# A change to a kernel

A Trainium2 kernel in Tile for eight cores. Each change is traced through the code before it is run; then its result is given, and at the end why.

## The inputs

From the reference program:

~~~python
kernel_name = 'mk_hybrid_d1_jaxref_r8_6f90a3'
~~~

The reference program's inputs, by name, type and shape, before any split over the cores:

~~~text
L0_attn_a_x: bfloat16 [4, 1024, 128]
L0_attn_a_w_attn: bfloat16 [256, 128]
L0_attn_a_b_attn: bfloat16 [256]
L0_attn_a_w_k2: bfloat16 [128, 128]
L0_attn_a_b_k2: bfloat16 [128]
L0_attn_a_w_proj: bfloat16 [128, 128]
L0_attn_a_b_proj: bfloat16 [128]
L0_attn_b_W_in: bfloat16 [128, 512]
L0_attn_b_conv_w: bfloat16 [256, 1, 4]
L0_attn_b_conv_b: bfloat16 [256]
L0_attn_b_W_x: bfloat16 [256, 96]
L0_attn_b_W_dt: bfloat16 [64, 256]
L0_attn_b_b_dt: bfloat16 [256]
L0_attn_b_A_log: bfloat16 [256, 16]
L0_attn_b_D: bfloat16 [256]
L0_attn_b_W_out: bfloat16 [256, 128]
L0_ffn_sw1: bfloat16 [128, 256]
L0_ffn_sw2: bfloat16 [128, 256]
L0_ffn_sw3: bfloat16 [256, 128]
L0_ffn_ew1: bfloat16 [8, 128, 256]
L0_ffn_ew2: bfloat16 [8, 128, 256]
L0_ffn_ew3: bfloat16 [8, 256, 128]
L0_ffn_rw: bfloat16 [128, 8]
L0_ffn_rb: bfloat16 [8]
~~~

## The kernel

This version passes the check below.

~~~python
import contextlib
import numpy as np
from concourse import mybir, bass
from concourse.libnrt import PhysicalAddress
from concourse.kernels.custom_comms.operand import DstId, remote_transfer
from concourse.kernels.custom_comms.subchip_allgather import plan
A = mybir.ActivationFunctionType
O = mybir.AluOpType
BF, HF, F32, U32 = mybir.dt.bfloat16, mybir.dt.float16, mybir.dt.float32, mybir.dt.uint32
T, D, NCH = 1024, 128, 2
L = T // NCH
LO = L // 2
NT, NO = L // 128, LO // 128
SC = 8.0 ** -0.5
def input_shard_spec():
    return {
        "L0_attn_a_x": (("core_a", "core_b"), None, None),
        "L0_attn_a_w_k2": ("hbm", None),
        "L0_attn_a_b_k2": ("hbm",),
        "L0_attn_b_W_dt": (None, "hbm"),
        "L0_attn_b_b_dt": ("hbm",),
        "L0_attn_b_A_log": ("hbm", None),
        "L0_attn_b_D": ("hbm",),
    }
class K:
    pass
def kernel(tc, ins, outs):
    nc = tc.nc
    V, S, G, PE = nc.vector, nc.scalar, nc.gpsimd, nc.tensor
    i_ = lambda n: ins["L0_" + n]
    k = K()
    with contextlib.ExitStack() as st:
        P = st.enter_context(tc.sbuf_pool(name="sb", bufs=1))
        PS = st.enter_context(tc.psum_pool(name="ps", bufs=1))
        DR = st.enter_context(tc.tile_pool(name="dr", bufs=1, space=bass.MemoryType.DRAM))
        def sb(name, shape, dt=HF, bufs=1):
            return P.tile(shape, dt, tag=name, name=name, bufs=bufs)
        def pt_(tag, bufs, shape=None, dt=F32):
            return PS.tile(shape or [128, 512], dt, tag=tag, name=tag, bufs=bufs)
        def sc():
            return pt_("sc", 2, [128, 2, 512])
        def pv():
            return pt_("pv", 1)
        def ab(c, dt=F32):
            if c:
                return pt_("sc", 2, [128, 2, 512] if dt == F32 else [128, 2, 1024], dt)[:, 0, :]
            return pt_("ab", 2, [128, 512] if dt == F32 else [128, 1024], dt)
        mm = ab
        def acc(c):
            return pv() if c else pt_("acc", 1)
        def exp_table():
            if k.table != "exp":
                S.preload_act_table_set("natural_log_exp_and_others")
                k.table = "exp"
        def silu_table():
            if k.table != "silu":
                S.preload_act_table_set("silu_and_others")
                k.table = "silu"
        k.table = None
        yfull = [sb(f"yfull{c}", [128, 2, 2, LO]) for c in range(NCH)]
        xm = [sb(f"xm{c}", [128, 3 + L]) for c in range(NCH)]
        yrec = [sb(f"yrec{c}", [128, 2, LO]) for c in range(NCH)]
        every = [sb(f"every{c}", [128, 8, NO * D], BF) for c in range(NCH)]
        cc = st.enter_context(tc.collective(
            replica_groups=[list(range(8))],
            shared_outs=[t[:] for t in yfull + xm + yrec + every], sems=4 * NCH))
        def send(slot, src_of, dst_of):
            for arm in tc.SwitchCoreId([mybir.EngineType.Pool], n=128):
                me = plan(2, 0)[arm.pa.phys]
                tr = []
                for d, w in enumerate(me.writes):
                    pa = PhysicalAddress.from_phys(w.dst)
                    tr.append(remote_transfer(
                        dst_ids=[DstId(rid=pa.rid, pnc=pa.pnc)], dma_engine_mask=w.engines,
                        remote_sem=cc.sems[slot].sem, src=src_of(d), dst=dst_of(me.rank)))
                cc.remote_dma_fused(tr)
        pid = nc.sync.partition_id()
        r = pid % 2
        nr = 1 - r
        pida = nc.scalar.partition_id()
        ra = pida % 2
        nra = 1 - ra
        table = np.zeros((128, 128 + 128 + 128 + 8 + 256 + 9), np.float32)
        ii = np.arange(128)
        table[:, 0:128] = np.eye(128)
        for a in range(128):
            for b in range(128):
                if a // 32 == b // 32 and a % 32 < 8 and b % 32 < 8:
                    table[a, 128 + b] = 1.0
                if a < b:
                    table[a, 256 + b] = 1.0
        table[:, 384:392] = np.arange(8)[None]
        for f in range(64):
            h, i = f // 8, f % 8
            table[f, 392 + (h // 4) * 128 + 32 * (h % 4) + i] = 1.0
        table[8::32, 648] = 1.0
        for f in range(64):
            table[f, 649 + f // 8] = 1.0
        vs = np.zeros((256, 64), np.float32)
        for c in range(2):
            for f in range(64):
                vs[c * 128 + 64 * c + f, f] = 1.0
        tabd = nc.inline_tensor(table, name="tabd")
        vsd = nc.inline_tensor(vs, name="vsd")
        xt = sb("xt", [128, 8, D], BF)
        xv = i_("attn_a_x")[0, :, :].rearrange("(n p) d -> p n d", p=128)
        nc.sync.dma_start(out=xt[:, 0:4, :], in_=xv[:, 0:4, :])
        tab = sb("tab", [128, 657], F32)
        nc.scalar.dma_start(out=tab[:], in_=tabd[:, :])
        wnat = sb("wnat", [64, 3, D], BF)
        wa = i_("attn_a_w_attn")
        nc.sync.dma_start(out=wnat[:, 0, :], in_=wa[bass.ds(r * 64, 64), :])
        nc.sync.dma_start(out=wnat[:, 1, :], in_=wa[bass.ds(r * 64 + 128, 64), :])
        nc.scalar.dma_start(out=wnat[:, 2, :], in_=i_("attn_a_w_k2")[:, :])
        bnat = sb("bnat", [64, 3], BF)
        ba = i_("attn_a_b_attn").rearrange("(a b) -> a b", b=1)
        nc.sync.dma_start(out=bnat[:, 0:1], in_=ba[bass.ds(r * 64, 64), :])
        nc.sync.dma_start(out=bnat[:, 1:2], in_=ba[bass.ds(r * 64 + 128, 64), :])
        nc.scalar.dma_start(out=bnat[:, 2:3], in_=i_("attn_a_b_k2").rearrange("(a b) -> a b", b=1)[:, :])
        vsel32 = sb("vsel32", [128, 64], F32)
        nc.scalar.dma_start(out=vsel32[:], in_=vsd[bass.ds(ra * 128, 128), :])
        nc.sync.dma_start(out=xt[:, 4:8, :], in_=xv[:, 4:8, :])
        xo = sb("xo", [128, NCH, NO, D], BF)
        for c in range(NCH):
            nc.scalar.dma_start(out=xo[:, c], in_=i_("attn_a_x")[0, bass.ds(ra * LO + c * L, LO), :].rearrange("(n p) d -> p n d", p=128))
        wpn = sb("wpn", [128, D], BF)
        nc.sync.dma_start(out=wpn[:], in_=i_("attn_a_w_proj")[:, :])
        bpr = sb("bpr", [1, D], BF)
        nc.sync.dma_start(out=bpr[:], in_=i_("attn_a_b_proj").rearrange("(a b) -> a b", a=1)[:, :])
        w1 = sb("w1", [128, 9, 256], BF)
        w2 = sb("w2", [128, 9, 256], BF)
        w3 = sb("w3", [128, 9, 2, D], BF)
        rw = sb("rw", [128, 8], BF)
        rb = sb("rb", [1, 8], BF)
        nc.sync.dma_start(out=rw[:], in_=i_("ffn_rw")[:, :])
        nc.sync.dma_start(out=rb[:], in_=i_("ffn_rb").rearrange("(a b) -> a b", a=1)[:, :])
        nc.sync.dma_start(out=w1[:, 8, :], in_=i_("ffn_sw1")[:, :])
        nc.sync.dma_start(out=w2[:, 8, :], in_=i_("ffn_sw2")[:, :])
        nc.sync.dma_start(out=w3[:, 8], in_=i_("ffn_sw3")[:, :].rearrange("(a p) d -> p a d", p=128))
        nc.sync.dma_start(out=w1[:, 0:8, :], in_=i_("ffn_ew1")[:, :, :].rearrange("e p h -> p e h"))
        nc.sync.dma_start(out=w2[:, 0:8, :], in_=i_("ffn_ew2")[:, :, :].rearrange("e p h -> p e h"))
        for a in range(2):
            nc.sync.dma_start(out=w3[:, 0:8, a, :], in_=i_("ffn_ew3")[:, a * 128:(a + 1) * 128, :].rearrange("e p d -> p e d"))
        winx = sb("winx", [128, 2, D], BF)
        winz = sb("winz", [128, D], BF)
        cwb = sb("cwb", [128, 2, D, 4], BF)
        cb = sb("cb", [128, 2], BF)
        wx = sb("wx", [128, 2, 96], BF)
        wdt = sb("wdt", [64, D], BF)
        bdt = sb("bdt", [1, D], BF)
        alog = sb("alog", [128, 16], BF)
        dcol = sb("dcol", [128, 1], BF)
        wo = sb("wo", [128, 2, D], BF)
        win = i_("attn_b_W_in")
        cw = i_("attn_b_conv_w")[:, :, :].rearrange("c a k -> a c k")
        cbd = i_("attn_b_conv_b").rearrange("(a b) -> a b", b=1)
        for o, rr in enumerate((r, nr)):
            nc.sync.dma_start(out=winx[:, o, :], in_=win[:, bass.ds(rr * 128, 128)])
            nc.sync.dma_start(out=cwb[:, o], in_=cw[:, bass.ds(rr * 128, 128), :].to_broadcast([128, 128, 4]))
            nc.sync.dma_start(out=cb[:, o:o + 1], in_=cbd[bass.ds(rr * 128, 128), :])
            nc.sync.dma_start(out=wx[:, o, :], in_=i_("attn_b_W_x")[bass.ds(rr * 128, 128), :])
        nc.sync.dma_start(out=winz[:], in_=win[:, bass.ds(r * 128 + 256, 128)])
        nc.sync.dma_start(out=wdt[:], in_=i_("attn_b_W_dt")[:, :])
        nc.sync.dma_start(out=bdt[:], in_=i_("attn_b_b_dt").rearrange("(a b) -> a b", a=1)[:, :])
        nc.sync.dma_start(out=alog[:], in_=i_("attn_b_A_log")[:, :])
        nc.sync.dma_start(out=dcol[:], in_=i_("attn_b_D").rearrange("(a b) -> a b", b=1)[:, :])
        nc.sync.dma_start(out=wo[:], in_=i_("attn_b_W_out")[:, :].rearrange("(a p) d -> p a d", p=128))
        idf = tab[:, 0:128]
        blockm = tab[:, 128:256]
        strict = tab[:, 256:384]
        row8 = tab[:, 648:649]
        headsel = tab[0:64, 649:657]
        iota8 = tab[:, 384:392]
        idb = sb("idb", [128, 128], BF)
        idh = sb("idh", [128, 128])
        selb = sb("selb", [64, 256], BF)
        vselh = sb("vselh", [128, 64])
        ones = sb("ones", [1, 512])
        G.memset(ones[:], 1.0)
        nhalf = sb("nhalf", [128, 8], F32)
        G.memset(nhalf[:], -0.5)
        V.tensor_copy(idh[:], idf)
        V.tensor_copy(idb[:], idf)
        V.tensor_copy(selb[:], tab[0:64, 392:648])
        V.tensor_copy(vselh[:], vsel32[:])
        S.preload_act_table_set("exp_and_others")
        def layernorm(xin, n, xout, name):
            stt = sb("stt", [128, 8, 6], F32, 2)
            mv = sb("mv", [128, 8, 2], F32, 2)
            ve = sb("ve", [128, 8], F32, 2)
            for t in range(n):
                V.bn_stats(stt[:, t, :], xin[:, t, :])
                V.bn_aggr(mv[:, t, :], stt[:, t, :])
            G.tensor_scalar(ve[:, 0:n], mv[:, 0:n, 1], 1e-5, None, op0=O.add)
            G.tensor_tensor(ve[:, 0:n], ve[:, 0:n], nhalf[:, 0:n], op=O.pow)
            for t in range(n):
                V.tensor_scalar(xout[:, t, :], xin[:, t, :], mv[:, t, 0:1], ve[:, t:t + 1], op0=O.subtract, op1=O.mult)
        wpad = sb("wpad", [128, 3, 256], BF)
        for m in range(3):
            ps = ab(0)
            PE.matmul(ps[:, 0:256], lhsT=wnat[:, m, :], rhs=selb[:], start=True, stop=True)
            S.copy(wpad[:, m, :], ps[:, 0:256])
        bcol = sb("bcol", [128, 2, 3], F32)
        ps = mm(0)
        for g in range(2):
            PE.matmul(ps[:, 3 * g:3 * g + 3], lhsT=selb[:, g * 128:(g + 1) * 128], rhs=bnat[:], start=(g == 0), stop=(g == 1))
        V.tensor_copy(bcol[:], ps[:, 0:6].rearrange("p (g m) -> p g m", g=2))
        V.tensor_scalar(bcol[:, :, 1], bcol[:, :, 1], row8, None, op0=O.add)
        bt = sb("bt", [128, 2], F32)
        V.tensor_scalar(bt[:], bcol[:, :, 2], 0.01 * SC, None, op0=O.mult)
        xn = sb("xn", [128, 8, D])
        xnT = sb("xnT", [128, T + 1])
        qT = sb("qT", [128, 2, T])
        kT = sb("kT", [128, 2, T])
        qaT = sb("qaT", [128, 2, T])
        kaT = sb("kaT", [128, 2, T])
        katok = sb("katok", [128, 8, 256])
        vaug = sb("vaug", [128, 8, 8, 32])
        vsh = sb("vsh", [128, 8, 64])
        yar = sb("yar", [128, 8, 8, 32])
        eau = sb("eau", [128, 8, 8, 32])
        k.S = None
        def xnorm(hf):
            tl = slice(4 * hf, 4 * hf + 4)
            layernorm(xt[:, tl], 4, xn[:, tl], "a")
            ps = mm(hf, HF)
            for t in range(4):
                PE.transpose(ps[:, t * 128:(t + 1) * 128], xn[:, 4 * hf + t, :], idh[:])
            V.tensor_copy(xnT[:, hf * 512:(hf + 1) * 512], ps[:, 0:512])
        def qkv(hf):
            cs = slice(hf * 512, hf * 512 + 512)
            ps = mm(0)
            for t in range(4):
                PE.matmul(ps[:, t * 64:(t + 1) * 64], lhsT=xnT[:, hf * 512 + t * 128:hf * 512 + t * 128 + 128], rhs=vselh[:], start=(t == 0), stop=(t == 3))
            for g in range(2):
                gs = slice(g * 128, g * 128 + 128)
                p1 = ab(0)
                PE.matmul(p1[:], lhsT=wpad[:, 0, gs], rhs=xnT[:, cs], start=True, stop=True)
                V.tensor_scalar(qT[:, g, cs], p1[:], bcol[:, g, 0:1], None, op0=O.add)
                p1 = ab(0)
                PE.matmul(p1[:], lhsT=wpad[:, 1, gs], rhs=xnT[:, cs], start=True, stop=True)
                S.activation(kT[:, g, cs], p1[:], A.Identity, bias=bcol[:, g, 1:2])
                if g == 0:
                    V.tensor_copy(vaug[:, 4 * hf:4 * hf + 4, :, 0:8], ps[:, 0:256].rearrange("p (t h i) -> p t h i", t=4, h=8))
        def qkv2(hf):
            cs = slice(hf * 512, hf * 512 + 512)
            for g in range(2):
                gs = slice(g * 128, g * 128 + 128)
                V.scalar_tensor_tensor(qaT[:, g, cs], qT[:, g, cs], 0.02, qT[:, g, cs], op0=O.mult, op1=O.min)
                p2 = ab(0)
                PE.matmul(p2[:], lhsT=wpad[:, 2, gs], rhs=xnT[:, cs], start=True, stop=True)
                S.activation(kaT[:, g, cs], p2[:], A.Tanh, bias=bt[:, g:g + 1], scale=0.01 * SC)
                V.tensor_scalar(kaT[:, g, cs], kaT[:, g, cs], 0.5 * SC, 0.5 * SC, op0=O.mult, op1=O.add)
        def vshift(ts):
            ps = mm(0)
            for t in ts:
                o = t * 128 + 1
                PE.matmul(ps[:, (t - ts[0]) * 64:(t - ts[0] + 1) * 64], lhsT=xnT[:, o:o + 128], rhs=vselh[:], start=(t == ts[0]), stop=(t == ts[-1]))
            n = len(ts)
            V.tensor_copy(vsh[:, ts[0]:ts[0] + n, :], ps[:, 0:n * 64].rearrange("p (t f) -> p t f", t=n))
        def katoks(hf):
            for g in range(2):
                ps = mm(0, HF)
                for t in range(4):
                    o = hf * 512 + t * 128
                    PE.transpose(ps[:, t * 128:(t + 1) * 128], kaT[:, g, o:o + 128], idh[:])
                V.tensor_copy(katok[:, 4 * hf:4 * hf + 4, g * 128:(g + 1) * 128], ps[:, 0:512].rearrange("p (t f) -> p t f", t=4))
        class Attn:
            def __init__(self, c):
                self.c, self.kb0 = c, c * NT
                kb0 = self.kb0
                packs = [[(kb, 0)] for kb in range(kb0)] + [[(kb0, 0)], [(kb0 + 1, 1), (kb0 + 3, 3)], [(kb0 + 2, 2)]]
                self.work = [(g, pk) for g in range(2) for pk in packs]
                self.i = 0
                self.pend = []
                self.y = [None, None]
                self.done = [False, False]
            def score(self):
                c = self.c
                g, pk = self.work[self.i]
                self.i += 1
                off, segs = 0, []
                for kb, dq in pk:
                    segs.append((kb, dq, off, L - 128 * dq))
                    off += L - 128 * dq
                pts = []
                for jp in range(2):
                    s_ = sc()
                    pt = sb("pt", [128, 2, 512], BF, 6)
                    for kb, dq, o, w in segs:
                        for jj in range(2):
                            j = 2 * jp + jj
                            rows = slice(32 * j, 32 * j + 9)
                            PE.matmul(s_[:, jj, o:o + w], lhsT=kT[rows, g, kb * 128:kb * 128 + 128],
                                      rhs=qT[rows, g, c * L + 128 * dq:c * L + L], start=True, stop=True, tile_position=(32 * j, 0))
                    S.activation(pt[:, :, 0:off], s_[:, :, 0:off], A.Exp, scale=SC)
                    for kb, dq, o, w in segs:
                        if kb >= self.kb0:
                            G.affine_select(out=pt[:, :, o:o + 128], in_=pt[:, :, o:o + 128], pattern=[[0, 2], [1, 128]],
                                            compare_op=O.is_ge, fill=0.0, base=0, channel_multiplier=-1)
                    pts.append(pt)
                self.pend.append((g, pts, segs))
            def pvmm(self):
                g, pts, segs = self.pend.pop(0)
                first = self.y[g] is None
                if first:
                    self.y[g] = pv()
                for kb, dq, o, w in segs:
                    for j in range(4):
                        PE.matmul(self.y[g][32 * j:32 * j + 32, 128 * dq:512], lhsT=vaug[:, kb, 4 * g + j, :], rhs=pts[j // 2][:, j % 2, o:o + w],
                                  start=first, stop=(kb == self.kb0 + 2), tile_position=(0, 32 * j))
                    first = False
                if segs[0][0] == self.kb0 + 2:
                    self.finish(g)
            def step(self, n=1):
                exp_table()
                for _ in range(n):
                    if self.i < len(self.work):
                        self.score()
                        if len(self.pend) > 1:
                            self.pvmm()
                    elif self.pend:
                        self.pvmm()
            def finish(self, g):
                kb0 = self.kb0
                ysb = sb("ysb", [128, 512], F32, 2)
                V.tensor_copy(ysb[:], self.y[g][:])
                ytp = mm(self.c)
                for t in range(NT):
                    PE.transpose(ytp[:, t * 128:(t + 1) * 128], ysb[:, t * 128:(t + 1) * 128], idf)
                rec = sb("rec", [128, NT, 4], F32, 2)
                yt4 = ytp[:].rearrange("p (t j i) -> p t j i", t=NT, j=4)
                V.reciprocal(rec[:], yt4[:, :, :, 8])
                tsl = slice(kb0, kb0 + NT)
                for t in range(NT):
                    V.tensor_tensor(yar[:, kb0 + t, 4 * g:4 * g + 4, 0:8], yt4[:, t, :, 0:8], rec[:, t, :].unsqueeze(2).to_broadcast([128, 4, 8]), op=O.mult)
                V.tensor_tensor(eau[:, tsl, 4 * g:4 * g + 4, 0:8], vsh[:, tsl].rearrange("p t (h i) -> p t h i", h=8)[:, :, 4 * g:4 * g + 4],
                                yar[:, tsl, 4 * g:4 * g + 4, 0:8], op=O.subtract)
        def ma_scores(c, tp):
            ma = sb("ma", [128, 4, 4, 128], HF, 2)
            for jp in range(2):
                s_ = [ab(0), ab(0)] if c == 0 else None
                if c:
                    s2 = sc()
                    s_ = [s2[:, 0, :], s2[:, 1, :]]
                for tt in range(2):
                    t = c * NT + 2 * tp + tt
                    ts = slice(t * 128, t * 128 + 128)
                    for g in range(2):
                        for jj in range(2):
                            j = 2 * jp + jj
                            rows = slice(32 * j, 32 * j + 8)
                            PE.matmul(s_[jj][:, tt * 256 + g * 128:tt * 256 + g * 128 + 128], lhsT=kaT[rows, g, ts], rhs=qaT[rows, g, ts],
                                      start=True, stop=True, tile_position=(32 * j, 0))
                if c:
                    V.tensor_tensor(ma[:, 2 * jp:2 * jp + 2].rearrange("p j a q -> p (j a) q"), s2[:].rearrange("p j (a q) -> p (j a) q", q=128), strict.unsqueeze(1).to_broadcast([128, 8, 128]), op=O.mult)
                else:
                    for jj in range(2):
                        V.tensor_tensor(ma[:, 2 * jp + jj], s_[jj][:].rearrange("p (a q) -> p a q", q=128), strict.unsqueeze(1).to_broadcast([128, 4, 128]), op=O.mult)
            return ma
        def ma_out(c, tp, ma, ysend):
            yT = pv()
            for tt in range(2):
                t = c * NT + 2 * tp + tt
                ts = slice(t * 128, t * 128 + 128)
                sn = None
                if t < 7:
                    sp = mm(c)
                    for g in range(2):
                        so = sp[:, g * 128:g * 128 + 128]
                        PE.matmul(so, lhsT=katok[:, t, g * 128:g * 128 + 128], rhs=eau[:, t, 4 * g:4 * g + 4, :].rearrange("p j i -> p (j i)"), start=(g == 0), stop=(g == 1 and k.S is None))
                        if k.S is not None:
                            PE.matmul(so, lhsT=idh[:], rhs=k.S[:, g, :], start=False, stop=(g == 1))
                    sn = sb("Sst", [128, 2, 128], HF, 3)
                    V.tensor_tensor(sn[:], sp[:, 0:256].rearrange("p (g f) -> p g f", g=2), blockm.unsqueeze(1).to_broadcast([128, 2, 128]), op=O.mult)
                for g in range(2):
                    yo = yT[:, g * 256 + tt * 128:g * 256 + tt * 128 + 128]
                    PE.matmul(yo, lhsT=yar[:, t, 4 * g:4 * g + 4, :].rearrange("p j i -> p (j i)"), rhs=idh[:], start=(tt == 0 and g == 0), stop=False)
                    if k.S is not None:
                        PE.matmul(yo, lhsT=k.S[:, g, :], rhs=qaT[:, g, ts], start=False, stop=False)
                    for j in range(4):
                        PE.matmul(yo[32 * j:32 * j + 32], lhsT=eau[:, t, 4 * g + j, :], rhs=ma[:, j, tt * 2 + g, :], start=False, stop=(tt == 1 and g == 1), tile_position=(0, 32 * j))
                if sn is not None:
                    k.S = sn
            half, pos = (2 * tp) // NO, (2 * tp) % NO
            V.tensor_copy(ysend[:, half, :, pos * 128:pos * 128 + 256], yT[:].rearrange("p (g t) -> p g t", g=2))
        def ma_all(c, mid=None):
            ysend = sb("ysend", [128, 2, 2, LO], HF, 2)
            for tp in range(NT // 2):
                ma_out(c, tp, ma_scores(c, tp), ysend)
                if mid:
                    mid()
            send(c, lambda d: ysend[:, d], lambda s: yfull[c][:, s])
        x1 = [sb(f"x1_{c}", [128, NO, D], F32) for c in range(NCH)]
        x2 = [sb(f"x2_{c}", [128, NO, D], F32) for c in range(NCH)]
        x3 = [sb(f"x3_{c}", [128, NO, D], F32) for c in range(NCH)]
        wpp = sb("wpp", [128, 4, 128], BF)
        bprh = sb("bprh", [1, D], BF)
        def proj(c):
            cc.wait_inc(cc.sems[c], 16, acquire=[yfull[c][:]])
            ps = mm(c)
            for t in range(NO):
                o = ps[:, t * 128:(t + 1) * 128]
                PE.matmul(o, lhsT=ones[:, 0:128], rhs=bprh[:], start=(t == 0), stop=False)
                for s in range(2):
                    for g in range(2):
                        PE.matmul(o, lhsT=yfull[c][:, s, g, t * 128:(t + 1) * 128], rhs=wpp[:, 2 * s + g, :], start=False, stop=(t == NO - 1 and s == 1 and g == 1))
            V.tensor_tensor(x1[c][:].rearrange("p t d -> p (t d)"), ps[:, 0:LO], xo[:, c].rearrange("p t d -> p (t d)"), op=O.add)
        def ffn_head(c, xin):
            f = K()
            f.c, f.xin = c, xin
            xf = sb("xf", [128, NO, D], HF, 2)
            layernorm(xin, NO, xf, "f")
            ps = mm(c, HF)
            for t in range(NO):
                PE.transpose(ps[:, t * 128:(t + 1) * 128], xf[:, t, :], idh[:])
            xT = f.xT = sb("xT", [128, LO], HF, 2)
            V.tensor_copy(xT[:], ps[:, 0:LO])
            lg = mm(c)
            for t in range(NO):
                o = lg[:, t * 8:t * 8 + 8]
                PE.matmul(o, lhsT=xT[:, t * 128:(t + 1) * 128], rhs=rw[:], start=(t == 0), stop=False)
                PE.matmul(o, lhsT=ones[:, 0:128], rhs=rb[:], start=False, stop=(t == NO - 1))
            lgs = sb("lgs", [128, NO, 8], F32, 2)
            mx = sb("mx", [128, NO, 8], F32, 2)
            mi = sb("mi", [128, NO, 8], U32, 2)
            mf = sb("mf", [128, NO, 2], F32, 2)
            gd = sb("gd", [128, NO], F32, 2)
            gw = sb("gw", [128, NO, 2], F32, 2)
            g1 = sb("g1", [128, NO, 8], F32, 2)
            g2 = sb("g2", [128, NO, 8], F32, 2)
            gt = f.gt = sb("gt", [128, NO, 8], HF, 2)
            V.tensor_copy(lgs[:], lg[:, 0:NO * 8].rearrange("p (t e) -> p t e", t=NO))
            for t in range(NO):
                V.max(mx[:, t, :], lgs[:, t, :])
                V.max_index(mi[:, t, :], mx[:, t, :], lgs[:, t, :])
            V.tensor_copy(mf[:], mi[:, :, 0:2])
            V.tensor_tensor(gd[:], mx[:, :, 0], mx[:, :, 1], op=O.subtract)
            silu_table()
            S.activation(gd[:], gd[:], A.Tanh, scale=0.5)
            V.tensor_scalar(gw[:, :, 0], gd[:], 0.5, 0.5, op0=O.mult, op1=O.add)
            V.tensor_scalar(gw[:, :, 1], gd[:], -0.5, 0.5, op0=O.mult, op1=O.add)
            for t in range(NO):
                V.tensor_scalar(g1[:, t, :], iota8, mf[:, t, 0:1], gw[:, t, 0:1], op0=O.is_equal, op1=O.mult)
                V.tensor_scalar(g2[:, t, :], iota8, mf[:, t, 1:2], gw[:, t, 1:2], op0=O.is_equal, op1=O.mult)
            V.tensor_tensor(gt[:], g1[:], g2[:], op=O.add)
            return f
        def ffn_body(f, xout, mid=None):
            c, xT, gt = f.c, f.xT, f.gt
            xg = sb("xg", [128, 8, LO], HF, 1)
            da = acc(c)
            pend = []
            silu_table()
            def down(last):
                e, h, hh = pend.pop(0)
                for t in range(NO):
                    PE.matmul(da[:, t * 128:(t + 1) * 128], lhsT=hh[:, t * 128:(t + 1) * 128], rhs=w3[:, e, h, :],
                              start=(e == 8 and h == 0 and t == 0), stop=(last and t == NO - 1))
            for e in [8] + list(range(8)):
                if e % 2 == 0 and e < 8:
                    s_ = ab(c)
                    for e4 in range(2):
                        for t in range(NO):
                            o = e4 * LO + t * 128
                            PE.matmul(s_[:, o:o + 128], lhsT=gt[:, t, e + e4:e + e4 + 1].to_broadcast([128, 128]), rhs=idh[:],
                                      start=(e4 == 0 and t == 0), stop=(e4 == 1 and t == NO - 1))
                    V.tensor_tensor(xg[:, e:e + 2, :], s_[:, 0:2 * LO].rearrange("p (b c) -> p b c", b=2), xT[:].unsqueeze(1).to_broadcast([128, 2, LO]), op=O.mult)
                xr = xT[:] if e == 8 else xg[:, e, :]
                for h in range(2):
                    s_ = ab(c)
                    PE.matmul(s_[:, 0:LO], lhsT=w1[:, e, h * 128:(h + 1) * 128], rhs=xT[:], start=True, stop=True)
                    PE.matmul(s_[:, 256:256 + LO], lhsT=w2[:, e, h * 128:(h + 1) * 128], rhs=xr, start=True, stop=True)
                    sl = sb("sl", [128, LO], HF, 4)
                    S.activation(sl[:], s_[:, 0:LO], A.Silu)
                    hh = sb("hh", [128, LO], HF, 4)
                    V.tensor_tensor(hh[:], sl[:], s_[:, 256:256 + LO], op=O.mult)
                    pend.append((e, h, hh))
                    if len(pend) > 2:
                        down(False)
                if mid:
                    mid()
            while pend:
                down(len(pend) == 1)
            V.tensor_tensor(xout[:].rearrange("p t d -> p (t d)"), da[:, 0:LO], f.xin[:].rearrange("p t d -> p (t d)"), op=O.add)
        wk = sb("wk", [128, 2, 4, D])
        cbf = sb("cbf", [128, 2], F32)
        na = sb("na", [128, 16], F32)
        dd = sb("dd", [128, 128])
        dcf = sb("dcf", [128, 1], F32)
        k.h = None
        def late_consts():
            wpz = sb("wpz", [128, 4, 4, 32], BF)
            G.memset(wpz[:], 0.0)
            G.tensor_copy(wpz[:, :, :, 0:8], wpn[:].rearrange("p (s j i) -> p s j i", s=4, j=4))
            ps = mm(0, BF)
            for s in range(4):
                PE.transpose(ps[:, s * 128:(s + 1) * 128], wpz[:, s].rearrange("p j i -> p (j i)"), idb[:])
            V.tensor_copy(wpp[:].rearrange("p s d -> p (s d)"), ps[:, 0:512])
            bpr2 = sb("bpr2", [1, D], F32)
            G.tensor_scalar(bpr2[:], bpr[:], 2.0, None, op0=O.mult)
            G.tensor_copy(bprh[:], bpr2[:])
            G.memset(xm[0][:, 0:3], 0.0)
            S.activation(na[:], alog[:], A.Exp)
            G.tensor_scalar(na[:], na[:], -1.0, None, op0=O.mult)
            for o in range(2):
                for q in range(4):
                    G.tensor_tensor(wk[:, o, q, :], winx[:, o, :], cwb[:, o, :, q], op=O.mult)
            G.tensor_copy(cbf[:], cb[:])
            G.tensor_copy(dcf[:], dcol[:])
            G.tensor_scalar(dd[:], idf, dcf[:, 0:1], None, op0=O.mult)
        def mamba_in(c):
            xf = sb("xf2", [128, NO, D], HF, 2)
            layernorm(x2[c], NO, xf, "m")
            ps = mm(c, HF)
            for t in range(NO):
                PE.transpose(ps[:, t * 128:(t + 1) * 128], xf[:, t, :], idh[:])
            xT = sb("xT2", [128, LO], HF, 2)
            V.tensor_copy(xT[:], ps[:, 0:LO])
            send(NCH + c, lambda d: xT[:], lambda s: xm[c][:, 3 + s * LO:3 + (s + 1) * LO])
        class Mamba:
            def __init__(self, c):
                self.c = c
            def head(self):
                c = self.c
                cc.wait_inc(cc.sems[NCH + c], 16, acquire=[xm[c][:]])
                if c:
                    V.tensor_copy(xm[c][:, 0:3], xm[c - 1][:, L:L + 3])
                silu_table()
                xc = self.xc = sb("xc", [128, 2, 512], HF, 2)
                for o in range(2):
                    s_ = ab(c)
                    for q in range(4):
                        PE.matmul(s_[:], lhsT=wk[:, o, q, :], rhs=xm[c][:, q:q + L], start=(q == 0), stop=(q == 3))
                    S.activation(xc[:, o, :], s_[:], A.Silu, bias=cbf[:, o:o + 1])
                zp = ab(c)
                PE.matmul(zp[:], lhsT=winz[:], rhs=xm[c][:, 3:3 + L], start=True, stop=True)
                self.zs = sb("zs", [128, 512], HF, 2)
                S.activation(self.zs[:], zp[:], A.Silu)
                xd = mm(c)
                for o in range(2):
                    PE.matmul(xd[0:96, :], lhsT=wx[:, o, :], rhs=xc[:, o, :], start=(o == 0), stop=(o == 1))
                xds = self.xds = sb("xds", [96, 512], HF, 2)
                V.tensor_copy(xds[:], xd[0:96, :])
                scr = DR.tile([32, 512], HF, tag=f"scr{c}", name=f"scr{c}")
                nc.sync.dma_start(out=scr[:, :], in_=xds[64:96, :])
                self.bcs = []
                for q in range(4):
                    bc = sb("bc", [128, 2, 4, 512], HF, 2)
                    for w in range(2):
                        nc.sync.dma_start(out=bc[:, w], in_=scr[16 * w + 4 * q:16 * w + 4 * q + 4, :].unsqueeze(0).to_broadcast([128, 4, 512]))
                    self.bcs.append(bc)
            def softplus(self):
                c, xc, xds = self.c, self.xc, self.xds
                dl = ab(c)
                PE.matmul(dl[:], lhsT=bdt[:], rhs=ones[:], start=True, stop=False)
                PE.matmul(dl[:], lhsT=wdt[:], rhs=xds[0:64, :], start=False, stop=True)
                t1 = sb("t1", [128, 512], F32)
                self.delta = delta = sb("delta", [128, 512], F32, 2)
                S.activation(t1[:], dl[:], A.Abs)
                exp_table()
                S.activation(t1[:], t1[:], A.Exp, scale=-1.0)
                S.activation(t1[:], t1[:], A.Ln, bias=1.0)
                V.scalar_tensor_tensor(delta[:], dl[:], 0.0, t1[:], op0=O.max, op1=O.add)
                self.u = sb("u", [128, 512], HF, 2)
                V.tensor_tensor(self.u[:], delta[:], xc[:, 0, :], op=O.mult)
                self.yp = acc(c)
                PE.matmul(self.yp[:], lhsT=dd[:], rhs=xc[:, 0, :], start=True, stop=False)
                self.hn = sb("hn", [128, 16], HF, 2)
            def quad(self, q, mid=None):
                exp_table()
                dA = sb("dA", [128, 4, 512], HF, 2)
                bb = sb("bb", [128, 4, 512], HF, 2)
                hs = sb("hs", [128, 4, 512], HF, 2)
                hc = sb("hc", [128, 4, 512], HF, 2)
                for n in range(4):
                    S.activation(dA[:, n, :], self.delta[:], A.Exp, scale=na[:, 4 * q + n:4 * q + n + 1])
                    if mid:
                        mid()
                for p in range(2):
                    G.tensor_tensor(bb[:, 2 * p:2 * p + 2], self.bcs[q][:, 0, 2 * p:2 * p + 2], self.u[:].unsqueeze(1).to_broadcast([128, 2, 512]), op=O.mult)
                for n in range(4):
                    V.tensor_tensor_scan(hs[:, n, :], dA[:, n, :], bb[:, n, :], 0.0 if k.h is None else k.h[:, 4 * q + n:4 * q + n + 1], O.mult, O.add)
                V.tensor_tensor(hc[:], hs[:], self.bcs[q][:, 1], op=O.mult)
                V.tensor_copy(self.hn[:, 4 * q:4 * q + 4], hs[:, :, 511])
                for n in range(4):
                    PE.matmul(self.yp[:], lhsT=idh[:], rhs=hc[:, n, :], start=False, stop=(q == 3 and n == 3))
            def tail(self):
                k.h = self.hn
                c = self.c
                ym = sb("ym", [128, 512], HF, 2)
                V.tensor_tensor(ym[:], self.yp[:], self.zs[:], op=O.mult)
                send(2 * NCH + c, lambda d: ym[:, d * LO:(d + 1) * LO], lambda s: yrec[c][:, s])
        def mamba_out(c):
            cc.wait_inc(cc.sems[2 * NCH + c], 16, acquire=[yrec[c][:]])
            ps = mm(c)
            for t in range(NO):
                for s in range(2):
                    PE.matmul(ps[:, t * 128:(t + 1) * 128], lhsT=yrec[c][:, s, t * 128:(t + 1) * 128], rhs=wo[:, s, :], start=(t == 0 and s == 0), stop=(t == NO - 1 and s == 1))
            V.tensor_tensor(x3[c][:].rearrange("p t d -> p (t d)"), ps[:, 0:LO], x2[c][:].rearrange("p t d -> p (t d)"), op=O.add)
        ov = outs[0][:, :, :].rearrange("b (c n p) d -> c p b n d", c=NCH, p=128)
        x4s = [sb(f"x4_{c}", [128, NO, D], BF) for c in range(NCH)]
        def bcast(c):
            cc.remote_dma_broadcast_einops(every[c][:], x4s[c][:].rearrange("p t d -> p (t d)"), remote_sem=cc.sems[3 * NCH + c], repeat="R p f -> S p R f")
        def store(c):
            cc.wait_inc(cc.sems[3 * NCH + c], 16, acquire=[every[c][:]])
            ev = every[c][:].rearrange("p (b r) (t d) -> p b (r t) d", b=4, t=NO)
            for b in range(4):
                (nc.sync if b % 2 else nc.scalar).dma_start(out=ov[c, :, b], in_=ev[:, b])
        with tc.manual_schedule(engines={mybir.EngineType.Activation}):
            G.memset(xnT[:, T:T + 1], 0.0)
            xnorm(0)
            G.memset(vaug[:], 0.0)
            G.memset(vaug[:, :, :, 8:9], 1.0)
            qkv(0)
            a0 = Attn(0)
            a0.step(1)
            xnorm(1)
            G.memset(yar[:], 0.0)
            qkv2(0)
            a0.step(2)
            G.memset(eau[:], 0.0)
            vshift([0, 1, 2, 3])
            katoks(0)
            a0.step(2)
            qkv(1)
            a0.step(4)
            late_consts()
            qkv2(1)
            a1 = Attn(1)
            a1.step(1)
            ma_all(0, lambda: a1.step(2))
            proj(0)
            a1.step(2)
            vshift([4, 5, 6, 7])
            katoks(1)
            f0 = ffn_head(0, x1[0])
            ffn_body(f0, x2[0])
            mamba_in(0)
            a1.step(20)
            m0 = Mamba(0)
            m0.head()
            m0.softplus()
            ma_all(1)
            m0.quad(0)
            m0.quad(1)
            proj(1)
            f1 = ffn_head(1, x1[1])
            ffn_body(f1, x2[1])
            mamba_in(1)
            m0.quad(2)
            m0.quad(3)
            m0.tail()
            mamba_out(0)
            f20 = ffn_head(0, x3[0])
            m1 = Mamba(1)
            m1.head()
            ffn_body(f20, x4s[0])
            m1.softplus()
            for q in range(4):
                m1.quad(q)
            bcast(0)
            store(0)
            m1.tail()
            mamba_out(1)
            f21 = ffn_head(1, x3[1])
            ffn_body(f21, x4s[1])
            bcast(1)
            store(1)
~~~

## The check

Each version is built for the chip and then run in the instruction-level simulator with its race detector on. The run must end, and the outputs must be finite and agree with the reference within bounds. A version can fail by a data race, a semaphore race, a deadlock, NaN or inf, wrong values, a read of memory that it has not written, or a refusal by the build. The simulator fills memory that was never written with NaN and refuses most reads of bytes that still belong to an earlier tile. Tile gives a tile its slot at its first write; tiles of one tag take their slots in the order in which the code first writes them, while other ready work may be reordered; a deadlock over slots is found when the kernel is built.

## Change 1, to the kernel above

~~~diff
--- before.py
+++ after.py
@@ -56,7 +56,7 @@
             if k.table != "silu":
                 S.preload_act_table_set("silu_and_others")
                 k.table = "silu"
-        k.table = None
+        k.table = "exp"
         yfull = [sb(f"yfull{c}", [128, 2, 2, LO]) for c in range(NCH)]
         xm = [sb(f"xm{c}", [128, 3 + L]) for c in range(NCH)]
         yrec = [sb(f"yrec{c}", [128, 2, LO]) for c in range(NCH)]
@@ -286,7 +286,7 @@
                 pts = []
                 for jp in range(2):
                     s_ = sc()
-                    pt = sb("pt", [128, 2, 512], BF, 6)
+                    pt = sb("pt", [128, 2, 512], BF, 5)
                     for kb, dq, o, w in segs:
                         for jj in range(2):
                             j = 2 * jp + jj
@@ -337,7 +337,7 @@
                 V.tensor_tensor(eau[:, tsl, 4 * g:4 * g + 4, 0:8], vsh[:, tsl].rearrange("p t (h i) -> p t h i", h=8)[:, :, 4 * g:4 * g + 4],
                                 yar[:, tsl, 4 * g:4 * g + 4, 0:8], op=O.subtract)
         def ma_scores(c, tp):
-            ma = sb("ma", [128, 4, 4, 128], HF, 2)
+            ma = sb("ma", [128, 4, 4, 128], HF, 1)
             for jp in range(2):
                 s_ = [ab(0), ab(0)] if c == 0 else None
                 if c:
@@ -385,7 +385,7 @@
             half, pos = (2 * tp) // NO, (2 * tp) % NO
             V.tensor_copy(ysend[:, half, :, pos * 128:pos * 128 + 256], yT[:].rearrange("p (g t) -> p g t", g=2))
         def ma_all(c, mid=None):
-            ysend = sb("ysend", [128, 2, 2, LO], HF, 2)
+            ysend = sb("ysend", [128, 2, 2, LO], HF, 1)
             for tp in range(NT // 2):
                 ma_out(c, tp, ma_scores(c, tp), ysend)
                 if mid:
@@ -397,7 +397,7 @@
         wpp = sb("wpp", [128, 4, 128], BF)
         bprh = sb("bprh", [1, D], BF)
         def proj(c):
-            cc.wait_inc(cc.sems[c], 16, acquire=[yfull[c][:]])
+            cc.wait_inc(cc.sems[c], 16, acquire=[yfull[c][:]], expected_ns=2500)
             ps = mm(c)
             for t in range(NO):
                 o = ps[:, t * 128:(t + 1) * 128]
@@ -406,7 +406,7 @@
                     for g in range(2):
                         PE.matmul(o, lhsT=yfull[c][:, s, g, t * 128:(t + 1) * 128], rhs=wpp[:, 2 * s + g, :], start=False, stop=(t == NO - 1 and s == 1 and g == 1))
             V.tensor_tensor(x1[c][:].rearrange("p t d -> p (t d)"), ps[:, 0:LO], xo[:, c].rearrange("p t d -> p (t d)"), op=O.add)
-        def ffn_head(c, xin):
+        def ffn_xT(c, xin):
             f = K()
             f.c, f.xin = c, xin
             xf = sb("xf", [128, NO, D], HF, 2)
@@ -416,6 +416,9 @@
                 PE.transpose(ps[:, t * 128:(t + 1) * 128], xf[:, t, :], idh[:])
             xT = f.xT = sb("xT", [128, LO], HF, 2)
             V.tensor_copy(xT[:], ps[:, 0:LO])
+            return f
+        def ffn_gates(f):
+            c, xT = f.c, f.xT
             lg = mm(c)
             for t in range(NO):
                 o = lg[:, t * 8:t * 8 + 8]
@@ -444,44 +447,59 @@
                 V.tensor_scalar(g1[:, t, :], iota8, mf[:, t, 0:1], gw[:, t, 0:1], op0=O.is_equal, op1=O.mult)
                 V.tensor_scalar(g2[:, t, :], iota8, mf[:, t, 1:2], gw[:, t, 1:2], op0=O.is_equal, op1=O.mult)
             V.tensor_tensor(gt[:], g1[:], g2[:], op=O.add)
-            return f
-        def ffn_body(f, xout, mid=None):
+        EXP = [8] + list(range(8))
+        def ffn_a(f, es):
+            silu_table()
+            if not hasattr(f, "sl"):
+                f.sl = sb("sl", [128, 9, 512], HF, 1)
+            for e in es:
+                s_ = ab(f.c)
+                for h in range(2):
+                    PE.matmul(s_[:, h * LO:(h + 1) * LO], lhsT=w1[:, e, h * 128:(h + 1) * 128], rhs=f.xT[:], start=True, stop=True)
+                S.activation(f.sl[:, e, :], s_[:], A.Silu)
+        def ffn_b(f, xout):
             c, xT, gt = f.c, f.xT, f.gt
             xg = sb("xg", [128, 8, LO], HF, 1)
             da = acc(c)
             pend = []
-            silu_table()
-            def down(last):
-                e, h, hh = pend.pop(0)
-                for t in range(NO):
-                    PE.matmul(da[:, t * 128:(t + 1) * 128], lhsT=hh[:, t * 128:(t + 1) * 128], rhs=w3[:, e, h, :],
-                              start=(e == 8 and h == 0 and t == 0), stop=(last and t == NO - 1))
-            for e in [8] + list(range(8)):
-                if e % 2 == 0 and e < 8:
-                    s_ = ab(c)
-                    for e4 in range(2):
-                        for t in range(NO):
-                            o = e4 * LO + t * 128
-                            PE.matmul(s_[:, o:o + 128], lhsT=gt[:, t, e + e4:e + e4 + 1].to_broadcast([128, 128]), rhs=idh[:],
-                                      start=(e4 == 0 and t == 0), stop=(e4 == 1 and t == NO - 1))
-                    V.tensor_tensor(xg[:, e:e + 2, :], s_[:, 0:2 * LO].rearrange("p (b c) -> p b c", b=2), xT[:].unsqueeze(1).to_broadcast([128, 2, LO]), op=O.mult)
+            def down():
+                e, hh = pend.pop(0)
+                for h in range(2):
+                    for t in range(NO):
+                        PE.matmul(da[:, t * 128:(t + 1) * 128], lhsT=hh[:, h * LO + t * 128:h * LO + (t + 1) * 128], rhs=w3[:, e, h, :],
+                                  start=(e == 8 and h == 0 and t == 0), stop=(e == 7 and h == 1 and t == NO - 1))
+            def gate(e):
+                s_ = ab(c)
+                for e4 in range(2):
+                    for t in range(NO):
+                        o = e4 * LO + t * 128
+                        PE.matmul(s_[:, o:o + 128], lhsT=gt[:, t, e + e4:e + e4 + 1].to_broadcast([128, 128]), rhs=idh[:],
+                                  start=(e4 == 0 and t == 0), stop=(e4 == 1 and t == NO - 1))
+                V.tensor_tensor(xg[:, e:e + 2, :], s_[:].rearrange("p (b c) -> p b c", b=2), xT[:].unsqueeze(1).to_broadcast([128, 2, LO]), op=O.mult)
+            for e in EXP:
                 xr = xT[:] if e == 8 else xg[:, e, :]
+                s_ = ab(c)
                 for h in range(2):
-                    s_ = ab(c)
-                    PE.matmul(s_[:, 0:LO], lhsT=w1[:, e, h * 128:(h + 1) * 128], rhs=xT[:], start=True, stop=True)
-                    PE.matmul(s_[:, 256:256 + LO], lhsT=w2[:, e, h * 128:(h + 1) * 128], rhs=xr, start=True, stop=True)
-                    sl = sb("sl", [128, LO], HF, 4)
-                    S.activation(sl[:], s_[:, 0:LO], A.Silu)
-                    hh = sb("hh", [128, LO], HF, 4)
-                    V.tensor_tensor(hh[:], sl[:], s_[:, 256:256 + LO], op=O.mult)
-                    pend.append((e, h, hh))
-                    if len(pend) > 2:
-                        down(False)
-                if mid:
-                    mid()
+                    PE.matmul(s_[:, h * LO:(h + 1) * LO], lhsT=w2[:, e, h * 128:(h + 1) * 128], rhs=xr, start=True, stop=True)
+                hh = sb("hh", [128, 512], HF, 3)
+                V.tensor_tensor(hh[:], f.sl[:, e, :], s_[:], op=O.mult)
+                pend.append((e, hh))
+                if e == 8:
+                    gate(0)
+                    gate(2)
+                elif e in (0, 2):
+                    gate(e + 4)
+                if len(pend) > 1:
+                    down()
             while pend:
-                down(len(pend) == 1)
+                down()
             V.tensor_tensor(xout[:].rearrange("p t d -> p (t d)"), da[:, 0:LO], f.xin[:].rearrange("p t d -> p (t d)"), op=O.add)
+        def ffn(c, xin, xout):
+            f = ffn_xT(c, xin)
+            ffn_a(f, [8])
+            ffn_gates(f)
+            ffn_a(f, range(8))
+            ffn_b(f, xout)
         wk = sb("wk", [128, 2, 4, D])
         cbf = sb("cbf", [128, 2], F32)
         na = sb("na", [128, 16], F32)
@@ -522,7 +540,7 @@
                 self.c = c
             def head(self):
                 c = self.c
-                cc.wait_inc(cc.sems[NCH + c], 16, acquire=[xm[c][:]])
+                cc.wait_inc(cc.sems[NCH + c], 16, acquire=[xm[c][:]], expected_ns=2500)
                 if c:
                     V.tensor_copy(xm[c][:, 0:3], xm[c - 1][:, L:L + 3])
                 silu_table()
@@ -556,22 +574,21 @@
                 PE.matmul(dl[:], lhsT=wdt[:], rhs=xds[0:64, :], start=False, stop=True)
                 t1 = sb("t1", [128, 512], F32)
                 self.delta = delta = sb("delta", [128, 512], F32, 2)
+                exp_table()
                 S.activation(t1[:], dl[:], A.Abs)
-                exp_table()
                 S.activation(t1[:], t1[:], A.Exp, scale=-1.0)
                 S.activation(t1[:], t1[:], A.Ln, bias=1.0)
                 V.scalar_tensor_tensor(delta[:], dl[:], 0.0, t1[:], op0=O.max, op1=O.add)
                 self.u = sb("u", [128, 512], HF, 2)
                 V.tensor_tensor(self.u[:], delta[:], xc[:, 0, :], op=O.mult)
-                self.yp = acc(c)
-                PE.matmul(self.yp[:], lhsT=dd[:], rhs=xc[:, 0, :], start=True, stop=False)
+                self.yp, self.hcs = None, []
                 self.hn = sb("hn", [128, 16], HF, 2)
             def quad(self, q, mid=None):
                 exp_table()
                 dA = sb("dA", [128, 4, 512], HF, 2)
                 bb = sb("bb", [128, 4, 512], HF, 2)
                 hs = sb("hs", [128, 4, 512], HF, 2)
-                hc = sb("hc", [128, 4, 512], HF, 2)
+                hc = sb("hc", [128, 4, 512], HF, 3)
                 for n in range(4):
                     S.activation(dA[:, n, :], self.delta[:], A.Exp, scale=na[:, 4 * q + n:4 * q + n + 1])
                     if mid:
@@ -580,10 +597,17 @@
                     G.tensor_tensor(bb[:, 2 * p:2 * p + 2], self.bcs[q][:, 0, 2 * p:2 * p + 2], self.u[:].unsqueeze(1).to_broadcast([128, 2, 512]), op=O.mult)
                 for n in range(4):
                     V.tensor_tensor_scan(hs[:, n, :], dA[:, n, :], bb[:, n, :], 0.0 if k.h is None else k.h[:, 4 * q + n:4 * q + n + 1], O.mult, O.add)
-                V.tensor_tensor(hc[:], hs[:], self.bcs[q][:, 1], op=O.mult)
+                for p in range(2):
+                    e_ = G if (2 * q + p) % 2 else V
+                    e_.tensor_tensor(hc[:, 2 * p:2 * p + 2], hs[:, 2 * p:2 * p + 2], self.bcs[q][:, 1, 2 * p:2 * p + 2], op=O.mult)
                 V.tensor_copy(self.hn[:, 4 * q:4 * q + 4], hs[:, :, 511])
+                self.hcs.append(hc)
+            def ysum(self, q):
+                if self.yp is None:
+                    self.yp = acc(self.c)
+                    PE.matmul(self.yp[:], lhsT=dd[:], rhs=self.xc[:, 0, :], start=True, stop=False)
                 for n in range(4):
-                    PE.matmul(self.yp[:], lhsT=idh[:], rhs=hc[:, n, :], start=False, stop=(q == 3 and n == 3))
+                    PE.matmul(self.yp[:], lhsT=idh[:], rhs=self.hcs[q][:, n, :], start=False, stop=(q == 3 and n == 3))
             def tail(self):
                 k.h = self.hn
                 c = self.c
@@ -591,7 +615,7 @@
                 V.tensor_tensor(ym[:], self.yp[:], self.zs[:], op=O.mult)
                 send(2 * NCH + c, lambda d: ym[:, d * LO:(d + 1) * LO], lambda s: yrec[c][:, s])
         def mamba_out(c):
-            cc.wait_inc(cc.sems[2 * NCH + c], 16, acquire=[yrec[c][:]])
+            cc.wait_inc(cc.sems[2 * NCH + c], 16, acquire=[yrec[c][:]], expected_ns=2500)
             ps = mm(c)
             for t in range(NO):
                 for s in range(2):
@@ -613,56 +637,65 @@
             G.memset(vaug[:, :, :, 8:9], 1.0)
             qkv(0)
             a0 = Attn(0)
+            qkv2(0)
             a0.step(1)
             xnorm(1)
             G.memset(yar[:], 0.0)
-            qkv2(0)
-            a0.step(2)
+            a0.step(1)
             G.memset(eau[:], 0.0)
             vshift([0, 1, 2, 3])
             katoks(0)
-            a0.step(2)
+            a0.step(3)
             qkv(1)
             a0.step(4)
             late_consts()
+            a1 = Attn(1)
+            k.table = "exp0"
+            a1.step(2)
+            ma_all(0, lambda: a1.step(1))
             qkv2(1)
-            a1 = Attn(1)
-            a1.step(1)
-            ma_all(0, lambda: a1.step(2))
-            proj(0)
-            a1.step(2)
             vshift([4, 5, 6, 7])
             katoks(1)
-            f0 = ffn_head(0, x1[0])
-            ffn_body(f0, x2[0])
+            a1.step(3)
+            proj(0)
+            f = ffn_xT(0, x1[0])
+            ffn_a(f, [8])
+            ffn_gates(f)
+            ffn_a(f, range(8))
+            ffn_b(f, x2[0])
+            a1.step(4)
             mamba_in(0)
             a1.step(20)
-            m0 = Mamba(0)
+            m0, m1 = Mamba(0), Mamba(1)
             m0.head()
             m0.softplus()
             ma_all(1)
             m0.quad(0)
             m0.quad(1)
-            proj(1)
-            f1 = ffn_head(1, x1[1])
-            ffn_body(f1, x2[1])
-            mamba_in(1)
+            with tc.high_priority(offset=400):
+                proj(1)
+                ffn(1, x1[1], x2[1])
+                mamba_in(1)
             m0.quad(2)
             m0.quad(3)
+            for q in range(4):
+                m0.ysum(q)
             m0.tail()
-            mamba_out(0)
-            f20 = ffn_head(0, x3[0])
-            m1 = Mamba(1)
             m1.head()
-            ffn_body(f20, x4s[0])
             m1.softplus()
+            m1.quad(0)
+            m1.quad(1)
+            with tc.high_priority(offset=400):
+                mamba_out(0)
+                ffn(0, x3[0], x4s[0])
+                bcast(0)
+            m1.quad(2)
+            m1.quad(3)
             for q in range(4):
-                m1.quad(q)
-            bcast(0)
+                m1.ysum(q)
+            m1.tail()
             store(0)
-            m1.tail()
             mamba_out(1)
-            f21 = ffn_head(1, x3[1])
-            ffn_body(f21, x4s[1])
+            ffn(1, x3[1], x4s[1])
             bcast(1)
             store(1)
~~~

### Trace

1. The diff, hunk by hunk.
- `k.table` starts as "exp", so the first `exp_table()` loads nothing.
- Tag `pt` goes from 6 to 5 slots, `ma` from 2 to 1, `ysend` from 2 to 1.
- The three first waits gain `expected_ns=2500`.
- `ffn_head`/`ffn_body` become `ffn_xT`, `ffn_gates`, `ffn_a`, `ffn_b`. `sl` becomes one [128, 9, 512] tile, and `hh` three [128, 512] tiles.
- `exp_table()` moves ahead of `Abs`.
- `hc` gets 3 slots, half of its multiplies go to GpSimd, and the sum over `hc` moves to `ysum`, which takes `acc` late.
- The main order changes. `qkv2(0)` is earlier. `qkv2(1)` now stands after `ma_all(0)`. `a1.step` runs as 2, 1+1, 3, 4, 20. Two high-priority blocks appear.

2. Tables. `S.preload_act_table_set("exp_and_others")` precedes the first step, and that set holds exp and tanh, as the Trainium skill's page on ScalarE: Activation LUTs states. `k.table = "exp0"` forces the natural-log set at `a1.step(2)`, before any `Ln`. This closes.

3. Space. `sl` grows 2048 to 9216 bytes, `hh` 2048 to 3072, `hc` 8192 to 12288. `pt` gives back 2048, `ma` 4096, `ysend` 2048. The net growth is 4096 bytes per partition, which is small against 28 MiB over 128 partitions. No refusal shows here.

4. `Attn(0)`. With `kb0 = 0` there are 3 packs per group and 6 in all, and 7 steps drain them; 1+1+3+4 = 9 suffice. The third `pvmm`, which calls `finish(0)`, falls in step 4, inside `a0.step(3)`, after `vshift([0, 1, 2, 3])` and both memsets. `vshift` reads `xnT` up to column 512, written by `xnorm(1)` before it. No unwritten read.

5. `Attn(1)` and the single `pv` slot. `kb0 = 4`, so a group has packs [0], [1], [2], [3], [4], [5, 7], [6]: seven. `step` pops a `pvmm` once two packs are pending.
- `a1.step(2)` scores packs 1 and 2 and emits `pvmm` 1, whose `self.y[g] = pv()` takes the only `pv` slot.
- That tile, y0, is last read by `V.tensor_copy(ysb[:], self.y[g][:])` in `finish(0)`, after `pvmm` 7.
- `pvmm` 7 needs the `Exp` of pack 7.

`ma_all(0)` follows, and `yT = pv()` for tp=0 is the next tile of the tag. It cannot be written before packs 3 to 7 have been exponentiated and multiplied.

6. Can packs 3 to 7 proceed while `yT` waits? Packs 3 and 4 come from the two `mid()` calls. Packs 5 to 7 come from `a1.step(3)`, which in code stands after `qkv2(1)`. The block is opened with `tc.manual_schedule(engines={mybir.EngineType.Activation})`, which by its name keeps ACT in the written order; its definition is not printed. PE and VectorE may be reordered. So on ACT the two `A.Tanh` instructions of `qkv2(1)` precede the `Exp` of packs 5, 6 and 7. The question becomes whether those Tanh inputs are independent of `yT`.

7. The Tanh input is `p2 = ab(0)`, tag `ab`, 2 slots. The earlier users of the tag inside `ma_all(0)`, in order, are these:
- `ma_scores(0, 0)`: 2 tiles for jp=0 and 2 for jp=1. They are copied into `ma` number 1, which is free, and are released.
- `ma_out` tp=0: `sp` for t=0 and t=1. These write `Sst` tiles 1 and 2 of 3 and are released, since they do not touch `yT`.
- `ma_scores(0, 1)`, jp=0: `s_ = [ab(0), ab(0)]` takes both slots. Their reader is `V.tensor_tensor(ma[:, 2 * jp + jj], ...)`, the first write of `ma` number 2.

8. Is there a slot for `ma` number 2? The tag now has one, held by `ma` number 1. Its last readers are `PE.matmul(yo[32 * j:32 * j + 32], ..., rhs=ma[:, j, tt * 2 + g, :], ...)` of tp=0, which write `yT`. By step 5 that `yT` has no slot until y0 is released. So both `ab` tiles of jp=0 stay held, and the two of jp=1 and all later `ab` tiles queue behind them. `p2` of `qkv2(1)` is among those, because tiles of a tag are first written in code order.

9. The cycle, closed:
- Exp of pack 5 follows the Tanh of `qkv2(1)` on ACT.
- Tanh needs `p2`, which needs an `ab` slot.
- `ab` is held until `ma` number 2 can be written.
- `ma` number 2 needs `ma` number 1 released, hence the tp=0 `yT` matmuls.
- `yT` needs the `pv` slot of y0.
- y0 needs `pvmm` 5 to 7, which need the Exps of packs 5 to 7.

Nothing on this ring depends on timing; priority cannot help either.

10. Does the original order have the same ring? There `qkv2(1)` precedes `ma_all(0)`, and steps 1+2+2+2 = 7 put the Exp of pack 7 on ACT with nothing from `ma_all(0)` ahead of it. Only tp=1 waited on y0, and `ma` had two slots. So the ring is new: it comes from one `ma` slot together with `qkv2(1)` between tp=1 and packs 5 to 7. The new code also has 2+1+1+3 = 7 packs before the FFN's Silu, but the Tanh now blocks the last three.

11. Would two `ma` slots have mattered? With two, the `ab` tiles of tp=1 would drain. Only `sp` of t=3 would be kept, since `Sst` number 4 waits on number 1, whose reader is the tp=0 `yT`. One `ab` slot would still rotate. The slot count of `ma` is therefore decisive.

12. The rest, briefly.
- `pt` with 5: pack 3 takes slot 5 and one freed by `pvmm` 1, which is ready.
- `hh` with 3: at most two are pending.
- `gate(0)` writes `xg` 0 and 1 before e=0 reads, and `gate(4)` and `gate(6)` precede their readers.
- `hc` with 3 and four quads: the fourth waits on `ysum(0)`, emitted later but free to run on PE once `acc` is free.
- GpSimd reads `hs` and `bcs` in SBUF, not PSUM, so the operands are legal.

13. Weighing. The slot cycle stands at `ma_all(0)`, early, and on every schedule that keeps ACT in written order. That reading of `manual_schedule` is the one assumption. No race or wrong value was found before it. The forecast is a deadlock over slots, found when the kernel is built.

Verdict before the run: it deadlocks (chance of passing: 10 in 100).

### Result

The version deadlocked.

~~~text
concourse.bass_interp.DeadlockException: Deadlock detected!
Tile pv_575 (needed by I-581, InstMatmult from kernel.py::378) is waiting for a slot of tag 'pv' (without tag= or offset=, a tile's tag is its name) of pool 'ps' (bufs=1); all of that tag's slots are held by pv_544.
Tile ma_625 (needed by I-636, InstTensorTensor from kernel.py::359) is waiting for a slot of tag 'ma' (without tag= or offset=, a tile's tag is its name) of pool 'sb' (bufs=1); all of that tag's slots are held by ma_550.
Tile ab_638 (needed by I-640, InstMatmult from kernel.py::353) is waiting for a slot of tag 'ab' (without tag= or offset=, a tile's tag is its name) of pool 'ps' (bufs=2); all of that tag's slots are held by ab_626, ab_627.
Tile sc_877 (needed by I-879, InstMatmult from kernel.py::294) is waiting for a slot of tag 'sc' (without tag= or offset=, a tile's tag is its name) of pool 'ps' (bufs=2); all of that tag's slots are held by sc_861, sc_867.
If the tiles on a line above must be live at the same time, raise bufs= for their tag or give some of them another tag.
Core 0, ins I-582, InstMatmult from kernel.py::382 deadlocked waiting for instruction I-581, InstMatmult from kernel.py::378 to start in instruction I-582
Core 0, ins I-583, InstMatmult from kernel.py::382 deadlocked waiting for instruction I-581, InstMatmult from kernel.py::378 to start in instruction I-583
Core 0, ins I-583, InstMatmult from kernel.py::382 deadlocked waiting for instruction I-582, InstMatmult from kernel.py::382 to start in instruction I-583
Core 0, ins I-584, InstMatmult from kernel.py::382 deadlocked waiting for instruction I-582, InstMatmult from kernel.py::382 to start in instruction I-584
Core 0, ins I-585, InstMatmult from kernel.py::382 deadlocked waiting for instruction I-583, InstMatmult from kernels/tile_own_c
~~~

## Trying a fix

Step 9 found this ring: pv_575 is `yT`, pv_544 y0; ma_625 waits on ma_550; ab_626, ab_627 block ab_638; sc_861, sc_867 likely await Exps behind Tanh. Packs 5 to 7 need their Exps first; a second `ma` slot costs 4096 bytes.

~~~diff
--- before.py
+++ after.py
@@ -654,8 +654,8 @@
             a1.step(2)
             ma_all(0, lambda: a1.step(1))
+            a1.step(3)
             qkv2(1)
             vshift([4, 5, 6, 7])
             katoks(1)
-            a1.step(3)
             proj(0)
             f = ffn_xT(0, x1[0])
~~~

Exps 5 to 7 use `sc` and `pt`, never `ab`, so `pvmm` 7 can finish y0, as original code also allows from a later step. Then `yT`, `ma` and `ab` drain, and Tanh follows. SBUF stays near 211936 bytes by count, under about 212,800; a second `ma` slot would exceed that. Risks are hidden faults later: the high-priority blocks, three `hc` slots, and one `ysend`. The ring itself looks closed. Chance of passing: 83 in 100.

The patched version passed the check.

The run confirms that placing `a1.step(3)` ahead of `qkv2(1)` opens the ring with one `ma` slot kept; the patched version was not run on a chip. The patch cures the fault for the check. It gives up the Tanh of `qkv2(1)` standing ahead of the Exps of packs 5 to 7, and keeps `qkv2(1)` after `ma_all(0)`. The byte totals of the forecast, and a refusal of a second `ma` slot, remain counts that no run tested.

## Why change 1 failed

The deciding rule comes from the check's text: tiles of one tag are first written in code order, and each waits for a slot. A holder whose release needs work queued behind its own waiters never lets go, if no other slot of the tag can come free.

In the first kernel `a1.step(1)` emits no `pvmm`, so tp=0's `yT` precedes y0. Two `ma` slots and `qkv2(1)` ahead of `ma_all(0)` also protected it.

On a chip. The build stops while the instructions are being ordered, so no program exists and nothing reaches a chip.

The trace in hindsight. The forecast of the trace was right. Steps 5 to 9 decided it and hold.

Step 10 is incomplete: it lays the ring to "one `ma` slot together with `qkv2(1)`" and leaves out the move from `a1.step(1)` to `a1.step(2)`, which puts y0 ahead of tp=0's `yT`.

Step 11, that two `ma` slots would have opened the ring, holds on a recount of slots but is not run. The patched version keeps one slot, so the count of `ma` is one link among several. Step 3 measures the growth against the whole SBUF and adds up no total, so it does not show that a second slot would fit.

Step 6 rested on `manual_schedule`, whose definition is not printed; the held `sc` tiles and the pass after a change of order on Activation support its reading. The patched version settles that the counts in step 12 stop nothing. No second fault showed.

To carry over. When calls are reordered or slots cut around a one-slot PSUM tag, list that tag's tiles in code order and trace what the holder needs before its release. Include work queued behind other starved tags on an engine kept in written order.
